# A change to a kernel

A Trainium2 kernel in Tile. Each change is traced through the code before it is run; then its result is given, and at the end why.

## The inputs

From the reference program:

~~~python
kernel_name = 'mk_adj_seq_d4_adj_256_b119c5'
~~~

The reference program's inputs, by name, type and shape:

~~~text
x: float32 [3327, 256]
adj: int32 [3327, 3327]
L0_gnn_Wt: float32 [64, 256]
L0_gnn_bt: float32 [64]
L0_gnn_Wa: float32 [1, 64]
L0_gnn_ba: float32 [1]
L0_gnn_Wp: float32 [256, 64]
L0_gnn_bp: float32 [256]
L0_gnn_gamma: float32 [256]
L0_gnn_beta: float32 [256]
L1_gnn_w_qkv: float32 [256, 768]
L1_gnn_w_proj: float32 [256, 256]
L1_gnn_b_proj: float32 [256]
L1_gnn_w1: float32 [256, 1024]
L1_gnn_b1: float32 [1024]
L1_gnn_w2: float32 [1024, 256]
L1_gnn_b2: float32 [256]
L1_gnn_g1: float32 [256]
L1_gnn_be1: float32 [256]
L1_gnn_g2: float32 [256]
L1_gnn_be2: float32 [256]
L2_gnn_w_qkv: float32 [256, 768]
L2_gnn_w_proj: float32 [256, 256]
L2_gnn_b_proj: float32 [256]
L2_gnn_w1: float32 [256, 1024]
L2_gnn_b1: float32 [1024]
L2_gnn_w2: float32 [1024, 256]
L2_gnn_b2: float32 [256]
L2_gnn_g1: float32 [256]
L2_gnn_be1: float32 [256]
L2_gnn_g2: float32 [256]
L2_gnn_be2: float32 [256]
L3_gnn_w_qkv: float32 [256, 768]
L3_gnn_w_proj: float32 [256, 256]
L3_gnn_b_proj: float32 [256]
L3_gnn_w1: float32 [256, 1024]
L3_gnn_b1: float32 [1024]
L3_gnn_w2: float32 [1024, 256]
L3_gnn_b2: float32 [256]
L3_gnn_g1: float32 [256]
L3_gnn_be1: float32 [256]
L3_gnn_g2: float32 [256]
L3_gnn_be2: float32 [256]
~~~

## The kernel

This version passes the check below. Parts that the changes do not touch are left out, as marked.

~~~python
from contextlib import ExitStack
import concourse.bass as bass
import concourse.tile as tile
from concourse import mybir
from concourse.masks import make_identity
from concourse._compat import with_exitstack
FP = mybir.dt.float32
BF = mybir.dt.bfloat16
I32 = mybir.dt.int32
U32 = mybir.dt.uint32
AF = mybir.ActivationFunctionType
ALU = mybir.AluOpType
AX = mybir.AxisListType
PSUM = bass.MemoryType.PSUM
DRAM = bass.MemoryType.DRAM
P = 128
N = 3327
D = 256
HEADS = 8
HD = D // HEADS
FF = 1024
H0 = 64
LAYERS = (1, 2, 3)
EPS = 1e-5
NEG0 = -9000000000000000.0
NEG = -1e30
SCALE = HD ** -0.5
NB = (N + P - 1) // P
NP = NB * P
LAST = N - (NB - 1) * P
ROWS = [P] * (NB - 1) + [LAST]
GROUPS = [list(range(g, min(g + 4, NB))) for g in range(0, NB, 4)]
FIN = [list(range(a, z)) for a, z in ((0, 4), (4, 8), (8, 12), (12, 16), (16, 20), (20, 23), (23, 25), (25, 26))]
CAPS = [34, 23, 22, 21, 20, 19, 19, 18, 18, 17, 17, 17, 16, 16, 15, 15, 15, 14, 14, 13, 13, 12, 12, 11, 10, 9]
LW = 40
BINS = 64
SEGS = 13
SEGW = 256
CAND = SEGS * 8
NODE = 2 * D + CAND + 1
KVW = 2 * D + 1
SLW = 2 * D + 16
SG = 4
SLOTS = 12
AHEAD = 3
NODES = 4
EARLY = 3
FH = FF // P // 2
ORDER = list(range(NB - 3, -1, -1)) + [NB - 2, NB - 1]
CHUNKS = [ORDER[k:k + 2][::-1] for k in range(0, NB - 2, 2)] + [[NB - 2], [NB - 1]]
@with_exitstack
def kernel_body(ctx: ExitStack, tc: tile.TileContext, ins, out: bass.AP):
    nc = tc.nc
    def wt(L, name):
        return ins[f"L{L}_gnn_{name}"]
    const = ctx.enter_context(tc.tile_pool(name="const", bufs=1))
    dram = ctx.enter_context(tc.tile_pool(name="dram", bufs=1, space=DRAM))
    small = ctx.enter_context(tc.tile_pool(name="small", bufs=4))
    ident = const.tile([P, P], FP, name="ident")
    make_identity(nc, ident)
    ident_bf = const.tile([P, P], BF, name="ident_bf")
    nc.vector.tensor_copy(ident_bf, ident)
    ones = const.tile([P, P], FP, name="ones")
    nc.vector.memset(ones, 1.0)
    zeros_bf = const.tile([1, 2 * P], BF, name="zeros_bf")
    nc.vector.memset(zeros_bf, 0.0)
    mhalf = const.tile([P, 4], FP, name="mhalf")
    nc.vector.memset(mhalf, -0.5)
    kv_dr = {L: dram.tile([NP, KVW if L == 1 else 2 * D], FP, name=f"kv{L}") for L in LAYERS}
    node_dr = dram.tile([NP, NODE], FP, name="node")
    cand_dr = dram.tile([NP, CAND + 1], FP, name="cand")
    q_dr = {L: dram.tile([P, NB, D], FP, name=f"q{L}") for L in LAYERS[1:]}
    perm = const.tile([P, NB], U32, name="perm")
    pv = const.tile([P, 3, 16], FP, name="pv")
    pf = const.tile([P, NB], FP, name="permf")
    lists = ctx.enter_context(tc.tile_pool(name="lists", bufs=1))
    idx = lists.tile([P, NB, LW], U32, name="idx")
    bias = lists.tile([P, NB, LW], FP, name="bias")
    found = lists.tile([P, NB, 2], FP, name="found")
    segb = lists.tile([P, SEGS, 8], FP, name="segb")
    for s in range(SEGS):
        nc.gpsimd.memset(segb[:, s, :], float(s * SEGW))
    wq_pool = ctx.enter_context(tc.tile_pool(name="wq", bufs=1))
    def load_wq(L):
        t = wq_pool.tile([P, 2, 3 * D], FP, tag="wq", name=f"wq{L}")
        nc.sync.dma_start(t, wt(L, "w_qkv").rearrange("(c p) n -> p c n", p=P))
        return t
    brow = const.tile([6, D], FP, name="brow")
    b3 = const.tile([6, 3, D], BF, name="b3")
    bsum = const.tile([3, 6, D], BF, name="bsum")
    ones3 = const.tile([3, P], BF, name="ones3")
    nc.vector.memset(ones3, 1.0)
    def bias_rows():
        for k in range(3):
            nc.vector.tensor_copy(b3[:, k, :], brow)
            if k < 2:
                nc.vector.tensor_sub(brow, brow, b3[:, k, :])
        for k in range(3):
            nc.sync.dma_start(bsum[k:k + 1, :, :], b3[:, k, :])
    def variances(views, name):
        n = len(views)
        mv = small.tile([P, 4, 2], FP, tag="mv", name=f"mv_{name}")
        for j, v in enumerate(views):
            st = small.tile([P, 6], FP, tag="st", name=f"st_{name}_{j}")
            nc.vector.bn_stats(st, v)
            nc.vector.bn_aggr(mv[:, j, :], st)
        r = small.tile([P, 4], FP, tag="rsig", name=f"rsig_{name}")
        nc.vector.tensor_scalar(r[:, :n], mv[:, :n, 1], EPS, None, ALU.add)
        return mv, r
    def powers(r, n):
        nc.gpsimd.tensor_tensor(r[:, :n], r[:, :n], mhalf[:, :n], ALU.pow)
    def moments(views, name):
        mv, r = variances(views, name)
        powers(r, len(views))
        return mv, r
    def normed(pool, views, mv, rs, name):
        n = len(views)
        nm = small.tile([P, 4], FP, tag="nmu", name=f"nmu_{name}")
        nc.vector.scalar_tensor_tensor(nm[:, :n], mv[:, :n, 0], -1.0, rs[:, :n], ALU.mult, ALU.mult)
        xns = []
        for j, v in enumerate(views):
            xn = pool.tile([P, D], FP, tag="xn", name=f"xn_{name}_{j}")
            nc.scalar.activation(xn, v, AF.Identity, bias=nm[:, j:j + 1], scale=rs[:, j:j + 1])
            xns.append(xn)
        return xns
    def turned(psum, dst, xns, gain, shift, name):
        pb = psum(f"pn_{name}").rearrange("p (c r) -> p c r", c=2)
        w = len(xns) * P
        for j, xn in enumerate(xns):
            for c in range(2):
                nc.tensor.transpose(pb[:, c, j * P:(j + 1) * P], xn[:, c * P:(c + 1) * P], ident)
        for c in range(2):
            nc.scalar.activation(dst[:, c, :w], pb[:, c, :w], AF.Identity,
                                 bias=shift[:, c:c + 1], scale=gain[:, c:c + 1])
    def norm_T(pool, psum, dst, views, gain, shift, name):
        mv, rs = moments(views, name)
        for j0 in range(0, len(views), 2):
            js = slice(j0, min(j0 + 2, len(views)))
            xns = normed(pool, views[js], mv[:, js, :], rs[:, js], f"{name}_{j0}")
            turned(psum, dst[:, :, j0 * P:], xns, gain, shift, f"{name}_{j0}")
    def gains(L, k):
        return pv[:, L - 1, 4 * k:4 * k + 2], pv[:, L - 1, 4 * k + 2:4 * k + 4]
    def qkv_rows(pool, psum, wq, hT, L, name):
        pk = psum(f"pk_{name}")
        for c in range(2):
            nc.tensor.matmul(pk, hT[:, c, :], wq[:, c, D:], start=(c == 0), stop=(c == 1))
        kv = pool.tile([P, 2 * D], FP, tag="kv", name=f"kvr_{name}")
        nc.scalar.copy(kv, pk)
        pq = psum(f"pq_{name}")
        for c in range(2):
            nc.tensor.matmul(pq[:, :D], hT[:, c, :], wq[:, c, :D], start=(c == 0), stop=(c == 1))
        q = pool.tile([P, D], FP, tag="qr", name=f"qr_{name}")
        nc.scalar.copy(q, pq[:, :D])
        return kv, q
    nodes_ = {}
    def node_rows(b):
        if b not in nodes_:
            nodes_[b] = lists.tile([P, NODE], FP, tag="node", bufs=NODES, name=f"node_{b}")
        nc.gpsimd.indirect_dma_start(
            out=nodes_[b], out_offset=None, in_=node_dr[:, :],
            in_offset=bass.IndirectOffsetOnAxis(ap=perm[:, b:b + 1], axis=0))
    def node_cand(b):
        nodes_[b] = lists.tile([P, NODE], FP, tag="node", bufs=NODES, name=f"node_{b}")
        nc.gpsimd.indirect_dma_start(
            out=nodes_[b][:, 2 * D:], out_offset=None, in_=cand_dr[:, :],
            in_offset=bass.IndirectOffsetOnAxis(ap=perm[:, b:b + 1], axis=0))
    def node_list(b):
        t = nodes_[b]
        cd = t[:, 2 * D:2 * D + CAND]
        nr = (CAPS[b] + 7) // 8
        w = 8 * nr
        cg = lists.tile([P, CAND], FP, tag="cg", bufs=2, name=f"cg_{b}")
        nc.vector.scalar_tensor_tensor(cg, cd, 0.0, segb.rearrange("p s k -> p (s k)"), ALU.is_gt, ALU.mult)
        nc.vector.tensor_add(cg, cg, cd)
        ls = lists.tile([P, LW], FP, tag="ls", bufs=2, name=f"ls_{b}")
        for k in range(nr):
            nc.vector.max(out=ls[:, 8 * k:8 * k + 8], in_=cg)
            if k < nr - 1:
                nc.vector.match_replace(out=cg, in_to_replace=ls[:, 8 * k:8 * k + 8], in_values=cg, imm_value=0.0)
        em = lists.tile([P, LW], FP, tag="em", bufs=2, name=f"em_{b}")
        own = lists.tile([P, 1], FP, tag="own", bufs=1, name=f"own_{b}")
        nc.vector.tensor_scalar(em[:, :w], ls[:, :w], 0.5, None, ALU.is_lt)
        nc.vector.tensor_scalar(own, pf[:, b:b + 1], 1.0, None, ALU.add)
        nc.vector.scalar_tensor_tensor(ls[:, :w], em[:, :w], own, ls[:, :w], ALU.mult, ALU.add)
        nc.vector.tensor_scalar(idx[:, b, :w], ls[:, :w], -1.0, None, ALU.add)
        nc.vector.tensor_scalar(bias[:, b, :w], em[:, :w], NEG, None, ALU.mult)
        nc.vector.tensor_reduce(found[:, b, 0:1], em[:, :w], AX.X, ALU.add)
        nc.scalar.copy(found[:, b, 1:2], t[:, 2 * D + CAND:])
    with ExitStack() as st, tc.manual_schedule():
        l0 = st.enter_context(tc.tile_pool(name="l0", bufs=1))
        l0w = st.enter_context(tc.tile_pool(name="l0w", bufs=2))
        ps_t = st.enter_context(tc.tile_pool(name="ps_t", bufs=2, space=PSUM))
        ps_a = st.enter_context(tc.tile_pool(name="ps_a", bufs=2, space=PSUM))
        ps_g = st.enter_context(tc.tile_pool(name="ps_g", bufs=4, space=PSUM))
        def big(name):
            return ps_g.tile([P, 512], FP, tag="g", name=name)
        x0 = l0.tile([P, NB, D], FP, name="x0")
        wt_raw = l0.tile([H0, D], FP, name="wt_raw")
        nc.scalar.dma_start(wt_raw, ins["L0_gnn_Wt"])
        wp_raw = l0.tile([P, 2, H0], FP, name="wp_raw")
        nc.scalar.dma_start(wp_raw, ins["L0_gnn_Wp"].rearrange("(c p) h -> p c h", p=P))
        nrow = 3 * D + 2 * H0 + 1
        row = l0w.tile([1, nrow], FP, tag="aT", bufs=3, name="row")
        o = 0
        for name, n in (("gamma", D), ("beta", D), ("bp", D), ("bt", H0), ("Wa", H0), ("ba", 1)):
            src = ins[f"L0_gnn_{name}"]
            nc.scalar.dma_start(row[:, o:o + n], src if len(src.shape) == 2 else src[None, :])
            o += n
        nc.vector.memset(x0[96:P, NB - 1, :], 0.0)
        for g, blocks in enumerate(GROUPS):
            full = [i for i in blocks if ROWS[i] == P]
            nc.sync.dma_start(x0[:, full[0]:full[0] + len(full), :],
                              ins["x"][full[0] * P:(full[-1] + 1) * P, :].rearrange("(k p) d -> p k d", p=P))
        for p0, p1 in ((0, 112), (112, LAST)):
            nc.sync.dma_start(x0[p0:p1, NB - 1, :], ins["x"][(NB - 1) * P + p0:(NB - 1) * P + p1, :])
        a32s, abfs = {}, {}
        def load(i):
            a32s[i] = l0w.tile([P, N], I32, tag="a32", bufs=3, name=f"a32_{i}")
            r = ROWS[i]
            for p0, p1 in (((0, P),) if r == P else ((0, 112), (112, r))):
                nc.sync.dma_start(a32s[i][p0:p1], ins["adj"][i * P + p0:i * P + p1, :])
        def cast(i):
            r = ROWS[i]
            abfs[i] = l0w.tile([P, NP], BF, tag="abf", bufs=3, name=f"abf_{i}")
            nc.gpsimd.memset(abfs[i][:, N:], 0.0)
            if r < P:
                nc.gpsimd.memset(abfs[i][96:P, :], 0.0)
            nc.scalar.copy(abfs[i][:r, :N], a32s.pop(i)[:r])
        load(0)
        load(1)
        load(2)
        cols = l0.tile([P, P], FP, name="cols")
        nc.vector.memset(cols, 0.0)
        for L in LAYERS:
            o = 16 * (L - 1)
            for k, name in ((0, "g1"), (2, "be1"), (4, "g2"), (6, "be2"), (8, "b1")):
                n = wt(L, name).shape[0] // P
                nc.sync.dma_start(cols[o + k:o + k + n, :], wt(L, name).rearrange("(c p) -> c p", p=P))
        for L in LAYERS:
            for k, name in enumerate(("b_proj", "b2")):
                r = 2 * (L - 1) + k
                nc.sync.dma_start(brow[r:r + 1, :], wt(L, name)[None, :])
        wq1 = load_wq(1)
        it_i = l0.tile([P, P], I32, name="it_i")
        nc.gpsimd.iota(it_i, pattern=[[1, P]], base=0, channel_multiplier=0)
        it = l0.tile([P, P], FP, name="it")
        nc.vector.tensor_copy(it, it_i)
        pid_i = l0.tile([P, 1], I32, name="pid_i")
        nc.gpsimd.iota(pid_i, pattern=[[0, 1]], base=0, channel_multiplier=1)
        pid = l0.tile([P, 1], FP, name="pid")
        nc.vector.tensor_copy(pid, pid_i)
        tri = l0.tile([P, P], BF, name="tri")
        nc.vector.tensor_scalar(tri, it, pid, None, ALU.is_gt)
        low = l0.tile([BINS, BINS], FP, name="low")
        nc.vector.tensor_scalar(low, it[:BINS, :BINS], pid[:BINS], None, ALU.is_lt)
        ones_bf = l0.tile([P, P], BF, name="ones_bf")
        nc.vector.memset(ones_bf, 1.0)
        num = l0.tile([P, SEGS, SEGW], BF, name="num")
        nc.gpsimd.iota(num[:, 0, :], pattern=[[1, SEGW]], base=1, channel_multiplier=0,
                       allow_small_or_imprecise_dtypes=True)
        for s in range(1, SEGS):
            nc.gpsimd.tensor_copy(num[:, s, :], num[:, 0, :])
        oh = l0.tile([P, NB, BINS], BF, name="oh")
        r1 = l0.tile([P, NB], FP, name="r1")
        seen = l0.tile([P, BINS], BF, name="seen")
        nc.gpsimd.memset(seen, 0.0)
        wtT = l0.tile([P, 2, H0], FP, name="wtT")
        wpT = l0.tile([H0, D], FP, name="wpT")
        for c in range(2):
            pt = big(f"pt_w{c}")
            nc.tensor.transpose(pt[:, :H0], wt_raw[:, c * P:(c + 1) * P], ident[:H0, :H0])
            nc.tensor.transpose(pt[:H0, P:2 * P], wp_raw[:, c, :], ident)
            nc.vector.tensor_copy(wtT[:, c, :], pt[:, :H0])
            nc.vector.tensor_copy(wpT[:, c * P:(c + 1) * P], pt[:H0, P:2 * P])
        rowb = l0.tile([P, nrow], FP, name="rowb")
        for c0 in range(0, nrow, 512):
            cw = min(512, nrow - c0)
            pb = big(f"pb_row{c0}")
            nc.tensor.matmul(pb[:, :cw], ones[0:1, :], row[:, c0:c0 + cw], start=True, stop=True)
            nc.scalar.copy(rowb[:, c0:c0 + cw], pb[:, :cw])
        gam_b, bet_b, bp_b = (rowb[:, k * D:(k + 1) * D] for k in range(3))
        bt_b = rowb[:, 3 * D:3 * D + H0]
        wa_b = rowb[:, 3 * D + H0:3 * D + 2 * H0]
        ba_b = rowb[:, nrow - 1:nrow]
        h_sb = l0w.tile([P, NB, H0], FP, tag="aT", bufs=3, name="h_sb")
        rest = l0w.tile([P, NB, H0], FP, tag="aT", bufs=3, name="h_rest")
        hs = l0.tile([P, NB, 3 * H0 + 1], BF, name="hs")
        nc.vector.memset(hs[:, :, 3 * H0:], 1.0)
        PAIRS = [list(range(b, b + 2)) for b in range(0, NB, 2)]
        xTs = {}
        def x_turned(m):
            xTs[m] = l0w.tile([P, 2, 2 * P], FP, tag="hT0", name=f"xT_{m}")
            pb = big(f"px_{m}").rearrange("p (c r) -> p c r", c=2)
            for j, i in enumerate(PAIRS[m]):
                for c in range(2):
                    nc.tensor.transpose(pb[:, c, j * P:(j + 1) * P], x0[:, i, c * P:(c + 1) * P], ident)
            nc.scalar.copy(xTs[m], pb)
        def h_rows(m):
            xT = xTs.pop(m)
            ph = big(f"ph_{m}")
            for j in range(2):
                for c in range(2):
                    nc.tensor.matmul(ph[:, j * H0:(j + 1) * H0], xT[:, c, j * P:(j + 1) * P],
                                     wtT[:, c, :], start=(c == 0), stop=(c == 1))
            bs = slice(2 * m, 2 * m + 2)
            nc.vector.tensor_add(h_sb[:, bs, :], ph[:, :2 * H0].rearrange("p (b h) -> p b h", b=2),
                                 bt_b[:, None, :].to_broadcast([P, 2, H0]))
            if m % 2 == 0 and m < len(PAIRS) - 1:
                return
            bs = slice(2 * m - 2 * (m % 2), 2 * m + 2)
            nc.vector.tensor_copy(hs[:, bs, :H0], h_sb[:, bs])
            nc.vector.tensor_sub(rest[:, bs], h_sb[:, bs], hs[:, bs, :H0])
            nc.vector.tensor_copy(hs[:, bs, H0:2 * H0], rest[:, bs])
            nc.vector.tensor_sub(rest[:, bs], rest[:, bs], hs[:, bs, H0:2 * H0])
            nc.vector.tensor_copy(hs[:, bs, 2 * H0:3 * H0], rest[:, bs])
        for m in range(len(PAIRS)):
            x_turned(m)
            if m:
                h_rows(m - 1)
        cast(0)
        h_rows(len(PAIRS) - 1)
        load(3)
        cast(1)
        allb = [P, NB, H0]
        nc.vector.tensor_mul(rest, h_sb, wa_b[:, None, :].to_broadcast(allb))
        s = l0.tile([P, NB], FP, name="s")
        nc.vector.tensor_reduce(s, rest, AX.X, ALU.add)
        nc.vector.tensor_scalar(s, s, ba_b, None, ALU.add)
        nc.vector.scalar_tensor_tensor(s, s, 0.2, s, ALU.mult, ALU.max)
        ph = big("phsum")
        for i in range(NB):
            r = ROWS[i]
            nc.tensor.matmul(ph[:, :H0], ones[:r, :], h_sb[:r, i, :], start=(i == 0), stop=(i == NB - 1))
        hsum = l0.tile([P, H0], FP, name="hsum")
        nc.scalar.copy(hsum, ph[:, :H0])
        accs = {}
        paT = {}
        def finish(f):
            blocks = FIN[f]
            n = len(blocks)
            b0 = blocks[0]
            acc = accs.pop(f)
            def sv(name):
                t = l0w.tile([P, 4], FP, tag=name, name=f"{name}_{f}")
                return t[:, :n]
            dc = small.tile([P, 4], FP, tag="dc", name=f"dc_{f}")
            nc.vector.tensor_scalar(dc[:, :n], acc[:, :n, 3 * H0], float(BINS - 1), None, ALU.min)
            o = oh[:, b0:b0 + n, :]
            nc.vector.tensor_tensor(o, it[:, None, :BINS].to_broadcast([P, n, BINS]),
                                    dc[:, :n, None].to_broadcast([P, n, BINS]), ALU.is_equal)
            deg = acc[:, :n, 3 * H0]
            sg = s[:, b0:b0 + n]
            non, ga, fa, m1, m0, tt, mx, z = (
# ... lines 354 to 368 left out
            hn = l0w.tile([P, 4, H0], FP, tag="hn", name=f"hn_{f}")[:, :n]
            nc.vector.tensor_add(hn, acc[:, :n, :H0], acc[:, :n, H0:2 * H0])
            nc.vector.tensor_add(hn, hn, acc[:, :n, 2 * H0:3 * H0])
            pc = big(f"pc_{f}").rearrange("p (b d) -> p b d", d=BINS)
            for j in range(n):
# ... lines 374 to 380 left out
            t = l0w.tile([P, 4, BINS], FP, tag="t3", name=f"cnt_{f}")
# ... lines 382 to 390 left out
            t3 = l0w.tile([P, 4, H0], FP, tag="t3", name=f"t3_{f}")[:, :n]
# ... lines 392 to 395 left out
            yield
            pt = big(f"ptn_{f}")
            for j in range(n):
                nc.tensor.transpose(pt[:H0, j * P:(j + 1) * P], hn[:, j, :], ident)
            yield
            nT = l0w.tile([H0, 4 * P], FP, tag="nT", bufs=1, name=f"nT_{f}")
            nc.scalar.copy(nT[:, :n * P], pt[:H0, :n * P])
            yield
            pps = []
            for j0 in range(0, n, 2):
                m = min(2, n - j0)
                ps = big(f"pp_{f}_{j0}").rearrange("p (b d) -> p b d", d=D)
                for j in range(j0, j0 + m):
                    nc.tensor.matmul(ps[:, j - j0, :], nT[:, j * P:(j + 1) * P], wpT, start=True, stop=True)
                pps.append((j0, m, ps))
            yield
            for j0, m, ps in pps:
# ... lines 413 to 419 left out
            nm = small.tile([P, 4], FP, tag="nmu", name=f"nm0_{f}")
            nc.vector.scalar_tensor_tensor(nm[:, :n], mv[:, :n, 0], -1.0, rs[:, :n], ALU.mult, ALU.mult)
            for j, xi in enumerate(views):
                nc.scalar.activation(xi, xi, AF.Identity, bias=nm[:, j:j + 1], scale=rs[:, j:j + 1])
            for j0 in range(0, n, 2):
# ... lines 425 to 430 left out
            for i in blocks:
                nc.sync.dma_start(node_dr[i * P:(i + 1) * P, :D], x0[:, i, :])
            yield
            for j0 in range(0, n, 2):
                js = slice(j0, min(j0 + 2, n))
                xns = normed(l0w, views[js], mv[:, js, :], rs[:, js], f"q1_{f}_{j0}")
                yield
                hT = l0w.tile([P, 2, 2 * P], FP, tag="hT0", name=f"hT0_{f}_{j0}")
                turned(big, hT, xns, *gains(1, 0), f"q1_{f}_{j0}")
                yield
                for j in range(len(xns)):
                    i = b0 + j0 + j
                    kv, q = qkv_rows(l0w, big, wq1, hT[:, :, j * P:(j + 1) * P], 1, f"1_{i}")
                    rs_ = slice(i * P, (i + 1) * P)
                    nc.sync.dma_start(kv_dr[1][rs_, :2 * D], kv)
                    nc.sync.dma_start(node_dr[rs_, D:2 * D], q)
                    yield
        def order():
            pc = big("pc_tot")
            nc.tensor.matmul(pc[:BINS, :P], seen, ones_bf, start=True, stop=True)
            cnt = l0.tile([BINS, P], FP, name="cntc")
            nc.vector.tensor_copy(cnt, pc[:BINS, :P])
            pb = big("pc_base")
            nc.tensor.matmul(pb[:, :BINS], cnt, low, start=True, stop=True)
            base = l0.tile([P, BINS], FP, name="base")
            nc.vector.tensor_copy(base, pb[:, :BINS])
            rest = l0w.tile([P, NB, BINS], FP, tag="aT", bufs=3, name="o_base")
            nc.vector.tensor_mul(rest, oh, base[:, None, :].to_broadcast([P, NB, BINS]))
            rank = l0.tile([P, NB], FP, name="rank")
            nc.vector.tensor_reduce(rank, rest, AX.X, ALU.add)
            nc.vector.tensor_add(rank, rank, r1)
            nc.sync.dma_start(kv_dr[1][:, 2 * D:KVW].rearrange("(k p) o -> p (k o)", p=P), rank)
            yield
            rk_i = l0.tile([P, 2, NB], I32, name="rk_i")
            nc.vector.tensor_copy(rk_i[:, 0, :], rank)
            nc.vector.tensor_scalar(rk_i[:, 1, :], rk_i[:, 0, :], 7, None, ALU.arith_shift_right)
            nc.vector.tensor_scalar(rk_i[:, 0, :], rk_i[:, 0, :], P - 1, None, ALU.bitwise_and)
            rk = l0.tile([P, 2, NB], FP, name="rk")
            nc.vector.tensor_copy(rk, rk_i)
            one_hi = l0.tile([P, NB, NB], BF, name="one_hi")
            nc.vector.tensor_tensor(one_hi, rk[:, 1, :, None].to_broadcast([P, NB, NB]),
                                    it[:, None, :NB].to_broadcast([P, NB, NB]), ALU.is_equal)
            ids = l0.tile([P, NB, 2, NB], BF, name="ids")
            nc.vector.tensor_scalar(ids[:, :, 0, :], one_hi, pid, None, ALU.mult)
            nc.vector.tensor_tensor(ids[:, :, 1, :], one_hi, it[:, :NB, None].to_broadcast([P, NB, NB]), ALU.mult)
            yield
            one_lo = l0w.tile([P, NB, P], BF, tag="aT", bufs=3, name="one_lo")
            pp = big("pp_perm")
            half = NB // 2
            for k0 in range(0, NB, half):
                bs = slice(k0, k0 + half)
                nc.vector.tensor_tensor(one_lo[:, bs], rk[:, 0, bs, None].to_broadcast([P, half, P]),
                                        it[:, None, :].to_broadcast([P, half, P]), ALU.is_equal)
                for k in range(k0, k0 + half):
                    nc.tensor.matmul(pp[:, :2 * NB], one_lo[:, k, :], ids[:, k, :, :].rearrange("p a b -> p (a b)"),
                                     start=(k == 0), stop=(k == NB - 1))
                yield
            lo_sb = l0.tile([P, 2, NB], FP, name="lo_sb")
            nc.vector.tensor_copy(lo_sb, pp[:, :2 * NB].rearrange("p (a b) -> p a b", a=2))
            nc.vector.scalar_tensor_tensor(pf, lo_sb[:, 1, :], float(P), lo_sb[:, 0, :], ALU.mult, ALU.add)
            nc.vector.tensor_copy(perm, pf)
            for b in ORDER[:EARLY]:
                node_cand(b)
            yield
            yield
            for b in ORDER[:EARLY]:
                node_list(b)
                yield
        under = []
        def steps(k):
            for _ in range(k):
                for e in list(under):
                    if next(e, 0) == 0:
                        under.remove(e)
        aTs, cands = {}, {}
        last_of = {b[-1]: f for f, b in enumerate(FIN)}
        first_of = {b[0]: f for f, b in enumerate(FIN)}
        in_fin = {i: (f, j) for f, b in enumerate(FIN) for j, i in enumerate(b)}
        def gains_in():
            pt = big("pt_cols")
            nc.tensor.transpose(pt[:, :P], cols, ident)
            nc.vector.tensor_copy(pv, pt[:, :48].rearrange("p (l k) -> p l k", l=3))
        for i in range(NB + 1):
            if i < NB:
                aTs[i] = l0w.tile([P, NB, P], BF, tag="aT", bufs=3, name=f"aT_{i}")
            if i:
                pa = ps_a.tile([P, 512], FP, tag="acc", name=f"pa_{i - 1}")
                ab3 = abfs.pop(i - 1).rearrange("p (s c) -> p s c", s=SEGS)
                cand = l0w.tile([P, CAND + 1], FP, tag="cand", name=f"cand_{i - 1}")
            for part, k0 in enumerate(range(0, NB, 8)):
                kn = min(8, NB - k0)
                if i < NB:
                    pt = ps_t.tile([P, 8, P], BF, tag="pt", name=f"pt_{i}_{k0}")
                    for m in range(kn):
                        nc.tensor.transpose(pt[:, m, :], abfs[i][:, (k0 + m) * P:(k0 + m + 1) * P], ident_bf)
                    nc.scalar.activation(aTs[i][:, k0:k0 + kn, :], pt[:, :kn, :], AF.Sign)
                if part == 1:
                    if 0 < i < NB - 1:
                        cast(i + 1)
                    if i + 3 < NB and i:
                        load(i + 3)
                    if i == 0:
                        gains_in()
                    if i == 1:
                        bias_rows()
                if i:
                    for k in range(k0, k0 + kn):
                        nc.tensor.matmul(pa[:, :3 * H0 + 1], aTs[i - 1][:, k, :], hs[:, k, :],
                                         start=(k == 0), stop=(k == NB - 1))
                    if part == 0:
                        nc.vector.tensor_mul(ab3, ab3, num)
                    for m in range(*((0, 2), (2, 6), (6, 10), (10, SEGS))[part]):
                        nc.vector.max(out=cand[:, 8 * m:8 * m + 8], in_=ab3[:, m, :])
                steps(1)
            if i:
                f, j = in_fin[i - 1]
                if j == 0:
                    accs[f] = l0w.tile([P, 4, 3 * H0 + 1], FP, tag="acc", name=f"acc_{f}")
                nc.scalar.copy(accs[f][:, j, :], pa[:, :3 * H0 + 1])
                nc.scalar.copy(cand[:, CAND:], accs[f][:, j, 3 * H0:])
                nc.sync.dma_start(cand_dr[(i - 1) * P:i * P, :], cand)
                nc.sync.dma_start(node_dr[(i - 1) * P:i * P, 2 * D:], cand)
                if i - 1 in last_of:
                    under.append(finish(last_of[i - 1]))
        steps(1)
        under.append(order())
        while under:
            steps(1)
    with ExitStack() as st:
        keep = st.enter_context(tc.tile_pool(name="keep", bufs=1))
        wts = st.enter_context(tc.tile_pool(name="wts", bufs=1))
        work = st.enter_context(tc.tile_pool(name="work", bufs=2))
        slots = st.enter_context(tc.tile_pool(name="slots", bufs=SLOTS))
        ps_g = st.enter_context(tc.tile_pool(name="ps2_g", bufs=4, space=PSUM))
        ps_o = st.enter_context(tc.tile_pool(name="ps2_o", bufs=2, space=PSUM))
        ps_q = st.enter_context(tc.tile_pool(name="ps2_q", bufs=2, space=PSUM))
        def gen(name):
            return ps_g.tile([P, 512], FP, tag="g", name=name)
        x_sb = keep.tile([P, NB, D], FP, name="x_sb")
        def node_x(b):
            nc.scalar.copy(x_sb[:, b, :], nodes_[b][:, :D])
        def load_weights(L):
            w = {}
            for name, c, n in (("w_proj", 2, D), ("w1", 2, FF), ("w2", 8, D)):
                w[name] = wts.tile([P, c, n], FP, tag=name, name=f"{name}_{L}")
                nc.sync.dma_start(w[name], wt(L, name).rearrange("(c p) n -> p c n", p=P))
            return w
        def tail(L, w, wqn, blocks, oT):
            n = len(blocks)
            b0 = blocks[0]
            tag = f"{L}_{b0}"
# ... lines 582 to 586 left out
            for j in range(n):
                for c in range(2):
                    nc.tensor.matmul(pp[:, j, :], oT[:, c, j * P:(j + 1) * P], w["w_proj"][:, c, :],
                                     start=False, stop=(c == 1 and j == n - 1))
            yield 1
            nc.vector.tensor_add(xi, xi, pp[:, :n, :])
# ... lines 593 to 598 left out
            fT = work.tile([P, 2, 2 * P], FP, tag="fT", name=f"fT_{tag}")
            turned(gen, fT, xns, *gains(L, 1), f"f{tag}")
            yield 1
            pd = None
            while hidden:
                yield 1
            hidden.append(tag)
            for h in range(2):
                gT = work.tile([P, FH, 2 * P], FP, tag="gT", name=f"gT_{tag}_{h}")
# ... lines 608 to 623 left out
                for j in range(n):
                    for f in range(FH):
                        nc.tensor.matmul(pd[:, j, :], gT[:, f, j * P:(j + 1) * P], w["w2"][:, h * FH + f, :],
                                         start=False, stop=(h == 1 and f == FH - 1 and j == n - 1))
                if h == 0:
                    yield 1
# ... lines 630 to 646 left out
            hT = work.tile([P, 2, 2 * P], FP, tag="fT", name=f"hT_{tag}")
            turned(gen, hT, xns, *gains(L + 1, 0), f"h{tag}")
            yield 1
            for j, b in enumerate(blocks):
                kv, q = qkv_rows(work, gen, wqn, hT[:, :, j * P:(j + 1) * P], L + 1, f"{L + 1}_{b}")
                nc.sync.dma_start(kv_dr[L + 1][b * P:(b + 1) * P, :], kv)
# ... lines 653 to 655 left out
        def cuts(b):
            n = -(-CAPS[b] // SG)
            at = [CAPS[b] * k // n for k in range(n + 1)]
            return list(zip(at[:-1], at[1:]))
        class Attend:
            def __init__(self, L, b):
                self.L, self.b, self.tag, self.S = L, b, f"{L}_{b}", CAPS[b]
                self.cuts = cuts(b)
                self.tiles = []
                self.vdone = 0
            def load_q(self):
                if self.L == LAYERS[0]:
                    self.q = nodes_[self.b][:, D:2 * D]
                else:
                    self.q = work.tile([P, D], FP, tag="q", bufs=3, name=f"q_{self.tag}")
                    nc.sync.dma_start(self.q, q_dr[self.L][:, self.b, :])
            def place_q(self):
                self.qp = ps_q.tile([P, 512], FP, tag="qp", name=f"qp_{self.tag}")
                nc.scalar.copy(self.qp[:, :D], self.q)
            def gather(self, g):
                a, z = self.cuts[g]
                t = slots.tile([P, SG, SLW], FP, tag="slot", name=f"sl_{self.tag}_{g}")
                w = KVW if self.L == LAYERS[0] else 2 * D
                for k in range(a, z):
                    nc.gpsimd.indirect_dma_start(
                        out=t[:, k - a, :w], out_offset=None, in_=kv_dr[self.L][:, :],
                        in_offset=bass.IndirectOffsetOnAxis(ap=idx[:, self.b, k:k + 1], axis=0))
                self.tiles.append(t)
            def scores(self, g):
                a, z = self.cuts[g]
                n = z - a
                if g == 0:
                    self.sc = work.tile([P, LW, HEADS], FP, tag="sc", name=f"sc_{self.tag}")
                if self.L == LAYERS[0]:
                    nc.scalar.copy(idx[:, self.b, a:z], self.tiles[g][:, :n, 2 * D])
                kq = self.tiles[g][:, :n, :D]
                nc.vector.tensor_mul(kq, kq, self.qp[:, None, :D].to_broadcast([P, n, D]))
                nc.vector.tensor_reduce(self.sc[:, a:z, :],
                                        kq.rearrange("p s (h d) -> p s h d", h=HEADS), AX.X, ALU.add)
            def exps(self):
                S = self.S
                scs = self.sc[:, :S, :]
                nc.vector.tensor_add(scs, scs, bias[:, self.b, :S, None].to_broadcast([P, S, HEADS]))
                mx = work.tile([P, HEADS], FP, tag="mx", name=f"mx_{self.tag}")
                nc.vector.tensor_reduce(mx, scs.rearrange("p s h -> p h s"), AX.X, ALU.max)
                nc.vector.tensor_sub(scs, scs, mx[:, None, :].to_broadcast([P, S, HEADS]))
                nc.scalar.activation(scs, scs, AF.Exp, scale=SCALE)
            def shares(self):
                S = self.S
                scs = self.sc[:, :S, :]
                sm = work.tile([P, HEADS], FP, tag="sm", name=f"sm_{self.tag}")
                nc.vector.tensor_reduce(sm, scs.rearrange("p s h -> p h s"), AX.X, ALU.add)
                nc.vector.reciprocal(sm, sm)
                self.pw = self.qp[:, :LW * HEADS].rearrange("p (s h) -> p s h", h=HEADS)
                nc.vector.tensor_mul(self.pw[:, :S, :], scs, sm[:, None, :].to_broadcast([P, S, HEADS]))
                self.po = ps_o.tile([P, 2, P], FP, tag="po", name=f"po_{self.tag}")
                nc.tensor.matmul(self.po.rearrange("p c r -> p (c r)"), zeros_bf[:, :P], zeros_bf,
                                 start=True, stop=False)
            def values(self, oT, j):
# ... lines 715 to 720 left out
                for k in range(n):
                    for c in range(2):
                        nc.tensor.matmul(self.po[:, c, :], t[:, k, D + c * P:D + (c + 1) * P], ident,
                                         is_transpose=True, start=False,
                                         stop=(a + k == self.S - 1 and c == 1))
                self.vdone += 1
                if self.vdone < len(self.cuts):
                    return False
                nc.scalar.copy(oT[:, :, j * P:(j + 1) * P], self.po)
                return True
        place = {b: (m, j) for m, blocks in enumerate(CHUNKS) for j, b in enumerate(blocks)}
        tails = []
        hidden = []
        def turn():
            for e in list(tails):
                e[0] -= 1
                if e[0] <= 0:
                    e[0] = next(e[1], None)
                    if e[0] is None:
                        tails.remove(e)
        def layer(L):
            w = load_weights(L)
            wqn = load_wq(L + 1) if L < LAYERS[-1] else None
            att = [Attend(L, b) for b in ORDER]
            todo = [(a, g) for a in att for g in range(len(a.cuts))]
            turns = len(todo)
            held = 0
            sent = 0
            oTs = {}
            left = [len(c) for c in CHUNKS]
            first = L == LAYERS[0]
            if first:
# ... lines 753 to 759 left out
            def part(a):
                m, j = place[a.b]
                if m not in oTs:
                    oTs[m] = work.tile([P, 2, 2 * P], FP, tag="oT", name=f"oT_{L}_{m}")
                if a.values(oTs[m], j):
                    left[m] -= 1
                    if not left[m]:
                        tails.append([1, tail(L, w, wqn, CHUNKS[m], oTs.pop(m))])
            now = 0
            for k, a in enumerate(att):
                n = len(a.cuts)
                if k + 2 < NB:
                    att[k + 2].load_q()
                for g in range(n):
                    if first and g == 0:
                        if k + EARLY < NB:
                            node_rows(ORDER[k + EARLY])
                        if EARLY <= k + 2 < NB:
                            node_list(ORDER[k + 2])
                            node_x(ORDER[k + 2])
                    while sent < turns and held < SLOTS and sent - now <= AHEAD:
                        todo[sent][0].gather(todo[sent][1])
                        sent += 1
# ... lines 783 to 787 left out
                    if before is not None:
                        if g == 0:
                            before.shares()
                        goal = -(-len(before.cuts) * (g + 1) // max(n - 1, 1))
                        while before.vdone < min(goal, len(before.cuts)):
                            part(before)
                            held -= 1
                            if before.vdone == len(before.cuts) and k + 1 < NB:
                                att[k + 1].place_q()
                    elif g == n - 1:
# ... lines 798 to 800 left out
            before.shares()
            while before.vdone < len(before.cuts):
                part(before)
                turn()
            while tails:
                turn()
        with tc.manual_schedule():
            for L in LAYERS:
                layer(L)
        capr = keep.tile([P, 3, NB], FP, name="capr")
        for m, c in enumerate(CAPS):
            nc.gpsimd.memset(capr[:, 0, m:m + 1], float(c))
            nc.gpsimd.memset(capr[:, 2, m:m + 1], float((c + 7) // 8 * 8))
        nc.gpsimd.memset(capr[:, 1, :], 1.0)
        pad = keep.tile([P, 1], FP, name="pad")
        nc.vector.tensor_scalar(pad, pf[:, NB - 1:], float(N), None, ALU.is_lt)
        nc.vector.tensor_copy(capr[:, 1, NB - 1:], pad)
        f1 = keep.tile([P, NB], FP, name="f1")
        f2 = keep.tile([P, NB], FP, name="f2")
# ... lines 820 to 826 left out
        fl = keep.tile([P, 2], FP, name="fl")
# ... lines 828 to 830 left out
        flag = const.tile([1, 1], I32, name="flag")
        nc.vector.tensor_scalar(flag, pfl[0:1, 0:1], 0.5, None, ALU.is_gt)
    general(tc, nc, ins, out, node_dr, flag, const, dram, ident, ones3, mhalf, pv, bsum)
def general(tc, nc, ins, out, node_dr, flag, const, dram, ident, ones3, mhalf, pv, bsum):
    fv = nc.values_load(flag[0:1, 0:1], min_val=0, max_val=1)
    adjp = dram.tile([NP, NP], I32, name="adjp")
    xg = dram.tile([NP, D], FP, name="xg")
    kTg = dram.tile([2, P, NP], FP, name="kTg")
    qTg = dram.tile([2, P, NP], FP, name="qTg")
    vg = dram.tile([NP, D], FP, name="vg")
    with tc.If(fv != 0), ExitStack() as st:
        gk = st.enter_context(tc.tile_pool(name="gk", bufs=1))
        gw = st.enter_context(tc.tile_pool(name="gw", bufs=1))
        ps = st.enter_context(tc.tile_pool(name="gps", bufs=2, space=PSUM))
        zero = gk.tile([P, NB], I32, name="zero")
# ... lines 846 to 848 left out
        nc.sync.dma_start(adjp[N:NP, :].rearrange("a (k p) -> p (a k)", p=P), zero)
        nc.sync.dma_start(xg[:, :], node_dr[:, :D])
        def norm(x, gain, shift, dst):
            s6 = gw.tile([P, 6], FP, tag="s6", name="s6")
            mv = gw.tile([P, 2], FP, tag="gmv", name="gmv")
            rs = gw.tile([P, 1], FP, tag="grs", name="grs")
# ... lines 855 to 858 left out
            xn = gw.tile([P, D], FP, tag="gxn", name="gxn")
            nc.vector.tensor_scalar(xn, x, mv[:, 0:1], rs, ALU.subtract, ALU.mult)
            pt = ps.tile([P, 512], FP, tag="a", name="gpt")
            for c in range(2):
                nc.tensor.transpose(pt[:, c * P:(c + 1) * P], xn[:, c * P:(c + 1) * P], ident)
                nc.scalar.activation(dst[:, c, :], pt[:, c * P:(c + 1) * P], AF.Identity,
                                     bias=shift[:, c:c + 1], scale=gain[:, c:c + 1])
        for L in LAYERS:
            wq, wp, w1, w2 = (gk.tile([P, c, n], FP, tag=name, name=f"g{name}{L}") for name, c, n in (
# ... lines 868 to 871 left out
            with tc.For_i(0, NP, P) as r0:
                x = gw.tile([P, D], FP, tag="gx", name="gx")
                nc.sync.dma_start(x, xg[bass.ds(r0, P), :])
                hT = gw.tile([P, 2, P], FP, tag="ghT", name="ghT")
                norm(x, pv[:, l, 0:2], pv[:, l, 2:4], hT)
                for which, dst in ((0, qTg), (1, kTg)):
                    for m in range(2):
                        pq = ps.tile([P, 512], FP, tag="b", name="gpq")
# ... lines 880 to 883 left out
                        t = gw.tile([P, P], FP, tag="gt", name="gt")
                        nc.vector.tensor_copy(t, pq[:, :P])
                        nc.sync.dma_start(dst[m, :, bass.ds(r0, P)], t)
                pq = ps.tile([P, 512], FP, tag="b", name="gpv")
                for c in range(2):
                    nc.tensor.matmul(pq[:, :D], hT[:, c, :], wq[:, c, 2 * D:], start=(c == 0), stop=(c == 1))
                t = gw.tile([P, D], FP, tag="gt2", name="gt2")
                nc.vector.tensor_copy(t, pq[:, :D])
                nc.sync.dma_start(vg[bass.ds(r0, P), :], t)
            kT = gk.tile([P, 2, NP], FP, tag="gkT", name=f"gkT{L}")
            for m in range(2):
                nc.sync.dma_start(kT[:, m, :], kTg[m, :, :])
            v = gk.tile([P, NB, D], FP, tag="gv", name=f"gv{L}")
            nc.sync.dma_start(v, vg.rearrange("(k p) d -> p k d", p=P))
            with tc.For_i(0, NP, P) as r0:
                ai = gw.tile([P, NP], I32, tag="gai", name="gai")
                nc.sync.dma_start(ai, adjp[bass.ds(r0, P), :])
                bi = gw.tile([P, NP], FP, tag="gbi", name="gbi")
                nc.vector.tensor_scalar(bi, ai, 0, NEG, ALU.is_equal, ALU.mult)
                x = gw.tile([P, D], FP, tag="gx", name="gx2")
                nc.sync.dma_start(x, xg[bass.ds(r0, P), :])
                qT = gw.tile([P, 2, P], FP, tag="gqT", name="gqT")
                for m in range(2):
                    nc.sync.dma_start(qT[:, m, :], qTg[m, :, bass.ds(r0, P)])
                o = gw.tile([P, D], FP, tag="go", name="go")
                for h in range(HEADS):
                    hg, p0 = h // 4, h % 4 * HD
                    sc = gw.tile([P, NP], FP, tag="gsc", name="gsc")
                    for c0 in range(0, NP, 512):
                        cw = min(512, NP - c0)
                        pq = ps.tile([P, 512], FP, tag="b", name="gps_s")
# ... lines 915 to 917 left out
                    mx = gw.tile([P, 1], FP, tag="gmx", name="gmx")
# ... lines 919 to 921 left out
                    sm = gw.tile([P, 1], FP, tag="gsm", name="gsm")
                    nc.vector.tensor_reduce(sm, sc, AX.X, ALU.add)
                    nc.vector.reciprocal(sm, sm)
                    po = ps.tile([P, 512], FP, tag="c", name="gpo")
                    for k0 in range(0, NB, 4):
                        kn = min(4, NB - k0)
                        pt = ps.tile([P, 512], FP, tag="a", name="gpe")
# ... lines 929 to 931 left out
                        eT = gw.tile([P, 512], FP, tag="geT", name="geT")
# ... lines 933 to 938 left out
                pt = ps.tile([P, 512], FP, tag="a", name="gpt2")
                for c in range(2):
                    nc.tensor.transpose(pt[:, c * P:(c + 1) * P], o[:, c * P:(c + 1) * P], ident)
                oT = gw.tile([P, 2 * P], FP, tag="goT", name="goT")
                nc.vector.tensor_copy(oT, pt[:, :2 * P])
                pp = ps.tile([P, 512], FP, tag="b", name="gpp")
# ... lines 945 to 948 left out
                fT = gw.tile([P, 2, P], FP, tag="ghT", name="gfT")
                norm(x, pv[:, l, 4:6], pv[:, l, 6:8], fT)
                gT = gw.tile([P, FF // P, P], FP, tag="ggT", name="ggT")
                for f in range(FF // P):
                    pu = ps.tile([P, 512], FP, tag="b", name="gpu")
# ... lines 954 to 957 left out
                pd = ps.tile([P, 512], FP, tag="c", name="gpd")
# ... lines 959 to 965 left out
_LN = ["w_qkv", "w_proj", "b_proj", "w1", "b1", "w2", "b2", "g1", "be1", "g2", "be2"]
_INS = ["x", "adj"] + [f"L0_gnn_{n}" for n in _L0] + [f"L{i}_gnn_{n}" for i in (1, 2, 3) for n in _LN]
def kernel(**inputs):
# ... lines 969 to 975 left out
    for name in _INS:
        a = _np.ascontiguousarray(inputs[name])
        arrays[f"in_{name}_dram"] = a
        ins[name] = nc.dram_tensor(f"in_{name}_dram", a.shape, _mybir.dt.from_np(a.dtype), kind="ExternalInput").ap()
    out = nc.dram_tensor("out_0_dram", (N, D), _mybir.dt.float32, kind="ExternalOutput").ap()
# ... lines 981 to 985 left out
~~~

## The check

Each version is built for the chip and then run in the instruction-level simulator with its race detector on. The run must end, and the outputs must be finite and agree with the reference within bounds. A version can fail by a data race, a semaphore race, a deadlock, NaN or inf, wrong values, a read of memory that it has not written, or a refusal by the build. The simulator fills memory that was never written with NaN and refuses most reads of bytes that still belong to an earlier tile. Tile gives a tile its slot at its first write; tiles of one tag take their slots in the order in which the code first writes them, while other ready work may be reordered; a deadlock over slots is found when the kernel is built.

## Change 1, to the kernel above

~~~diff
--- before.py
+++ after.py
@@ -83,7 +83,7 @@
     wq_pool = ctx.enter_context(tc.tile_pool(name="wq", bufs=1))
     def load_wq(L):
         t = wq_pool.tile([P, 2, 3 * D], FP, tag="wq", name=f"wq{L}")
-        nc.sync.dma_start(t, wt(L, "w_qkv").rearrange("(c p) n -> p c n", p=P))
+        nc.scalar.dma_start(t, wt(L, "w_qkv").rearrange("(c p) n -> p c n", p=P))
         return t
     brow = const.tile([6, D], FP, name="brow")
     b3 = const.tile([6, 3, D], BF, name="b3")
@@ -186,7 +186,7 @@
         nc.vector.tensor_scalar(bias[:, b, :w], em[:, :w], NEG, None, ALU.mult)
         nc.vector.tensor_reduce(found[:, b, 0:1], em[:, :w], AX.X, ALU.add)
         nc.scalar.copy(found[:, b, 1:2], t[:, 2 * D + CAND:])
-    with ExitStack() as st, tc.manual_schedule():
+    with ExitStack() as st:
         l0 = st.enter_context(tc.tile_pool(name="l0", bufs=1))
         l0w = st.enter_context(tc.tile_pool(name="l0w", bufs=2))
         ps_t = st.enter_context(tc.tile_pool(name="ps_t", bufs=2, space=PSUM))
@@ -315,12 +315,7 @@
             nc.vector.tensor_copy(hs[:, bs, 2 * H0:3 * H0], rest[:, bs])
         for m in range(len(PAIRS)):
             x_turned(m)
-            if m:
-                h_rows(m - 1)
-        cast(0)
-        h_rows(len(PAIRS) - 1)
-        load(3)
-        cast(1)
+            h_rows(m)
         allb = [P, NB, H0]
         nc.vector.tensor_mul(rest, h_sb, wa_b[:, None, :].to_broadcast(allb))
         s = l0.tile([P, NB], FP, name="s")
@@ -510,49 +505,43 @@
             pt = big("pt_cols")
             nc.tensor.transpose(pt[:, :P], cols, ident)
             nc.vector.tensor_copy(pv, pt[:, :48].rearrange("p (l k) -> p l k", l=3))
-        for i in range(NB + 1):
-            if i < NB:
-                aTs[i] = l0w.tile([P, NB, P], BF, tag="aT", bufs=3, name=f"aT_{i}")
-            if i:
-                pa = ps_a.tile([P, 512], FP, tag="acc", name=f"pa_{i - 1}")
-                ab3 = abfs.pop(i - 1).rearrange("p (s c) -> p s c", s=SEGS)
-                cand = l0w.tile([P, CAND + 1], FP, tag="cand", name=f"cand_{i - 1}")
-            for part, k0 in enumerate(range(0, NB, 8)):
+        gains_in()
+        bias_rows()
+        for i in range(NB):
+            if i > 2:
+                load(i)
+            cast(i)
+            abf = abfs.pop(i)
+            aT = l0w.tile([P, NB, P], BF, tag="aT", bufs=3, name=f"aT_{i}")
+            for k0 in range(0, NB, 8):
                 kn = min(8, NB - k0)
-                if i < NB:
-                    pt = ps_t.tile([P, 8, P], BF, tag="pt", name=f"pt_{i}_{k0}")
-                    for m in range(kn):
-                        nc.tensor.transpose(pt[:, m, :], abfs[i][:, (k0 + m) * P:(k0 + m + 1) * P], ident_bf)
-                    nc.scalar.activation(aTs[i][:, k0:k0 + kn, :], pt[:, :kn, :], AF.Sign)
-                if part == 1:
-                    if 0 < i < NB - 1:
-                        cast(i + 1)
-                    if i + 3 < NB and i:
-                        load(i + 3)
-                    if i == 0:
-                        gains_in()
-                    if i == 1:
-                        bias_rows()
-                if i:
-                    for k in range(k0, k0 + kn):
-                        nc.tensor.matmul(pa[:, :3 * H0 + 1], aTs[i - 1][:, k, :], hs[:, k, :],
-                                         start=(k == 0), stop=(k == NB - 1))
-                    if part == 0:
-                        nc.vector.tensor_mul(ab3, ab3, num)
-                    for m in range(*((0, 2), (2, 6), (6, 10), (10, SEGS))[part]):
-                        nc.vector.max(out=cand[:, 8 * m:8 * m + 8], in_=ab3[:, m, :])
-                steps(1)
-            if i:
-                f, j = in_fin[i - 1]
-                if j == 0:
-                    accs[f] = l0w.tile([P, 4, 3 * H0 + 1], FP, tag="acc", name=f"acc_{f}")
-                nc.scalar.copy(accs[f][:, j, :], pa[:, :3 * H0 + 1])
-                nc.scalar.copy(cand[:, CAND:], accs[f][:, j, 3 * H0:])
-                nc.sync.dma_start(cand_dr[(i - 1) * P:i * P, :], cand)
-                nc.sync.dma_start(node_dr[(i - 1) * P:i * P, 2 * D:], cand)
-                if i - 1 in last_of:
-                    under.append(finish(last_of[i - 1]))
-        steps(1)
+                pt = ps_t.tile([P, 8, P], BF, tag="pt", name=f"pt_{i}_{k0}")
+                for m in range(kn):
+                    nc.tensor.transpose(pt[:, m, :], abf[:, (k0 + m) * P:(k0 + m + 1) * P], ident_bf)
+                nc.scalar.activation(aT[:, k0:k0 + kn, :], pt[:, :kn, :], AF.Sign)
+            pa = ps_a.tile([P, 512], FP, tag="acc", name=f"pa_{i}")
+            for k in range(NB):
+                nc.tensor.matmul(pa[:, :3 * H0 + 1], aT[:, k, :], hs[:, k, :],
+                                 start=(k == 0), stop=(k == NB - 1))
+            cand = l0w.tile([P, CAND + 1], FP, tag="cand", name=f"cand_{i}")
+            ab3 = abf.rearrange("p (s c) -> p s c", s=SEGS)
+            nc.vector.tensor_mul(ab3, ab3, num)
+            for m in range(SEGS):
+                nc.vector.max(out=cand[:, 8 * m:8 * m + 8], in_=ab3[:, m, :])
+            f, j = in_fin[i]
+            if j == 0:
+                accs[f] = l0w.tile([P, 4, 3 * H0 + 1], FP, tag="acc", name=f"acc_{f}")
+            nc.scalar.copy(accs[f][:, j, :], pa[:, :3 * H0 + 1])
+            nc.scalar.copy(cand[:, CAND:], accs[f][:, j, 3 * H0:])
+            nc.sync.dma_start(cand_dr[i * P:(i + 1) * P, :], cand)
+            nc.sync.dma_start(node_dr[i * P:(i + 1) * P, 2 * D:], cand)
+            if i in last_of:
+                under.append(finish(last_of[i]))
+                if i <= FIN[-3][-1]:
+                    while under:
+                        steps(1)
+                else:
+                    next(under[-1])
         under.append(order())
         while under:
             steps(1)
~~~

### Trace

**Step 1, the hunks.**
- `load_wq`: the weight DMA moves from `nc.sync` to `nc.scalar`; tag `wq`, one slot, three uses.
- First `with`: `tc.manual_schedule()` is dropped for the first phase; the layers keep theirs.
- Pair loop: `h_rows(m)` directly follows `x_turned(m)`; `cast(0)`, `load(3)`, `cast(1)` leave. Tags `hT0`, `g`, `aT`.
- Main loop: 27 software-pipelined trips become 26 plain ones. Tags `a32`, `abf`, `aT`, `pt`, `acc` (PSUM and SBUF), `cand`. `gains_in` and `bias_rows` move ahead of it. Finishes drain at once up to block 22; the last two are only started there.

**Step 2, the weight load.** Scalar may issue a plain HWDGE copy, and the shape is unchanged. Could scalar stall for ever on the single `wq` slot? `wq1` is the first tile, so nothing precedes it. `wq2` waits for the `pk` and `pq` matmuls of the finishes. Those need `g` slots that scalar frees with `nc.scalar.copy(kv, pk)`, which is earlier code than `layer(1)`. `wq3` waits for layer 1's readers of `wq2`, and `while tails: turn()` issues all of them before `layer(2)` begins. No later scalar instruction is needed by an earlier reader.

**Step 3, pair loop.** NB = 26 gives 13 pairs.
- m = 0: `xTs[0]` is written, then popped by `h_rows(0)`; `h_sb[:, 0:2]` is written and the function returns.
- m = 1: `bs = slice(0, 4)`; `hs` and `rest` are written.
- m = 12: even but not below 12, so `bs = slice(24, 26)` is handled.

All 26 blocks of `hs` are written before the first `pa` matmul. `ph_m` holds two accumulation groups in one bank; j = 0 ends (`c == 1`) before j = 1 starts and clears the bits. Both read the same `xT` tile, whose single scalar copy readies them together, and no later group goes back to the first one's columns. Nothing here makes group 1 ready ahead of group 0.

**Step 4, the adjacency slots.** `load(0..2)` fill three `a32` slots before the loop.
- i = 0: no load; `cast(0)` writes `abf_0` and is `a32_0`'s last reader.
- i = 3: `load(3)` takes the slot freed by `cast(0)`.
- i = 25: `load(25)`, then `cast(25)` with r = 127: partitions 96 to 127 are zeroed, then 0 to 126 are copied.

Column 3327 is zeroed by `memset(abfs[i][:, N:], 0.0)`. Each block is loaded and cast once, and popped once. Is row 127 of block 25 unwritten? The second memset covers it.

**Step 5, reads of `abf` against the in-place multiply.** Transposes read `abf` for k0 = 0, 8, 16, 24 (kn = 8, 8, 8, 2); afterwards `nc.vector.tensor_mul(ab3, ab3, num)` overwrites it. The multiply is later in the code and Tile tracks the write-after-read dependency, so dropping the manual order does not free vector to run early. `aT` gets all 26 columns before the matmuls k = 0..25. Thirteen `max` calls fill `cand` columns 0..103, and the copy fills 104. Every byte of the DMAed `cand` is written.

**Step 6, tag `aT`, three slots.** First writes run in the order `row`, `h_sb`, `rest`, `aT_0`, `aT_1`, and so on, then `o_base`, `one_lo`. `aT_0` takes `row`'s slot once `rowb` is built. `aT_1` and `aT_2` need `h_sb` and `rest`, last read visibly by the `phsum` matmuls and the `s` reduction, both before the loop. The left-out lines of `finish` first run after block 3, when `aT_3` has already been placed; in the earlier version the first finish also came after those slots had been handed on. `o_base` and `one_lo` wait only for `pa` matmuls, which are older.

**Step 7, the moved `gains_in` and `bias_rows`.** `cols` is memset and filled by earlier DMAs, `brow`'s six rows come from six earlier DMAs. `pt_cols` is one `g` bank with a vector copy right after it. Readers of `pv` are later. These close.

**Step 8, finishes.** `FIN[-3][-1]` is 22. At i = 3, 7, 11, 15, 19, 22 the sole generator is run to its end, each after `accs[f]` has all its columns. At i = 24, f = 6 (blocks 23, 24) is appended and `next` runs its first part; i = 25 does the same for f = 7. `acc` has two slots: `acc_6` and `acc_7`. Then `order()` is appended, and the first round is f6 part, f7 part, order part. Does `order` read `seen`, `oh` and `r1` before they are complete? `oh` is written at the printed head of `finish`. The writers of `seen` and `r1` are left out; f7 has run two resumptions before order's first one, as it had before the change, and f6 has also run two.

**Step 9, f6 and f7 now run in lockstep.** The earlier code gave f6 four more steps, so this is new. Tag `nT` has one slot. In one round f6 issues the `nT_6` copy and f7 the `nT_7` copy, while the `pp_6` matmuls reading `nT_6` appear a round later. Is that a cycle?
- `nT_7`'s copy on scalar waits for `pp_6` on TensorE.
- `pp_6` needs `nT_6`, already copied, plus a `g` slot.
- `g` order is `pc_tot`, `pc_base`, `ptn_6`, `ptn_7`, `pp_perm`, `pp_6`, `pp_7`. `ptn_7` stays held until `nT_7`; `ptn_6` goes with `nT_6`; `pc_tot` and `pc_base` are freed by the vector copies to `cnt` and `base`.

So `pp_6` gets a bank, `nT_6` is released, and `nT_7` proceeds. The wait runs one way.

**Step 10, the other shared tags in lockstep.** `xn` has two slots: f6 fills both, `xn_7` waits for f6's transposes, which need only a `g` bank for `pn`. `pp_perm` occupies one bank over three rounds, and its copy depends on `one_lo` and `ids`, not on what f6 or f7 issue after their first two parts; three banks remain. `hT0` has one tile per finish, two slots. `kv` and `qr` are written and sent within a part. `t3` is used as `cnt` then `t3` by each finish; some readers are left out. The `sv` tags have two slots, one per finish. No third finish is alive.

**Step 11, automatic scheduling.** Tile orders accesses by tile history, DRAM tiles from the `dram` pool included. `node_cand` reads `cand_dr` after all 26 writes; `node_rows` in the layer reads `node_dr` after the finishes. PSUM use is 2 + 2 + 4 = 8 banks, unchanged. No name that a closure of `finish` or `order` needs is rebound by the loop: `s` remains the score tile.

**Step 12, forecast.** Values are the same arithmetic in another order. The riskiest new access is `nT_7`'s write into the one `nT` slot while `nT_6` still has readers in later code; it closes because `nc.tensor.matmul(ps[:, j - j0, :], nT[:, j * P:(j + 1) * P], wpT, ...)` for f6 waits on nothing that `nT_7` holds back. What remains is a slot deadlock through left-out lines of `finish` or the reordering of the scheduler. The version is expected to pass.

Verdict before the run: it passes the check (chance of passing: 84 in 100).

### Result

The version passed the check. It also gave the right result on a Trainium2 chip.

## Why change 1 passed

A near version deadlocked:

~~~text
DeadlockException: Deadlock detected!
Tile wq2_4270 (needed by I-4271, InstDMACopy from kernel.py::86) is waiting for a slot of tag 'wq' of pool 'wq' (bufs=1); all of that tag's slots are held by wq1_180.
Tile hT0_7_0_4147 (needed by I-4151, InstActivation from kernel.py::133) is waiting for a slot of tag 'hT0' of pool 'l0w' (bufs=2); all of that tag's slots are held by hT0_5_0_4131, hT0_6_0_4139.
If the tiles on a line above must be live at the same time, raise bufs= for their tag or give some of them another tag.
  line 970, in kernel: with _tile.TileContext(nc) as tc:
~~~

From that version to this one:

~~~diff
--- before.py
+++ after.py
@@ -538,5 +538,5 @@
             if i in last_of:
                 under.append(finish(last_of[i]))
-                if i < FIN[-3][-1]:
+                if i <= FIN[-3][-1]:
                     while under:
                         steps(1)
~~~

The tightest place is the end of the adjacency loop, where finish generators overlap. Tag `hT0` in pool `l0w` has `bufs=2`. The line `if i <= FIN[-3][-1]:`, with `FIN[-3][-1]` = 22, drains finish 5 (blocks 20 to 22) at `i` = 22 before anything follows. Only finish 6 (blocks 23, 24) and finish 7 (block 25) then advance together. Each makes one such tile, `hT0_6_0` and `hT0_7_0`, so two slots suffice.

In the near version `i < FIN[-3][-1]` is false at 22, so finish 5 is only started by `next(under[-1])`. Three finishes then step in lockstep. In one round each writes its `hT0` tile, and the `qkv_rows` matmuls that read them begin a round later. The message shows exactly this: `hT0_7_0_4147` waits while `hT0_5_0_4131` and `hT0_6_0_4139` hold both slots. `wq2_4270` waits behind `wq1_180`, likely because the remaining `qkv_rows` calls still need `wq1`. The message does not print what closes the cycle; likely the waiting scalar activation stands before work on which the release of the two held tiles depends.

The slot count comes from the code, and the blocked tiles from the message.

The trace in hindsight. The forecast was right. Step 8 found that blocks up to 22 are drained, and step 10 decided the case: "`hT0` has one tile per finish, two slots" and "No third finish is alive." The refusal of the near version confirms that this count matters. 

Step 12 put the greatest risk on `nT`, while the near version's message names `hT0` and `wq`, not `nT`. Steps 6, 8 and 10 rested partly on left-out lines of `finish`: readers of `h_sb` and `t3`, and the writers of `seen` and `r1`. The simulator pass settles that none of these failed in this build, and the stated chip run gave the right result. The near version has no chip result, since Tile refused it while building.

To carry over. When a change alters how many generators advance in lockstep, count the live tiles of each tag they share at each yield against its `bufs`, taking the boundary comparison literally at its last index.
